# A change to a kernel

A Trainium2 kernel in raw Bass for eight cores. Each change is traced through the code before it is run; then its result is given, and at the end why.

## The inputs

The reference program's inputs, by name, type and shape, before any split over the cores:

~~~text
x: float32 [32, 64, 128]
ctx_1024: float32 [32, 64, 128]
mask_BxS2_bk0: bool [32, 64]
L0_attn_in_proj_w: float32 [128, 512]
L0_attn_conv_w: float32 [256, 1, 3]
L0_attn_conv_b: float32 [256]
L0_attn_x_proj_w: float32 [256, 288]
L0_attn_dt_proj_w: float32 [256, 256]
L0_attn_dt_proj_b: float32 [256]
L0_attn_out_proj_w: float32 [256, 128]
L0_attn_A_log: float32 [256, 16]
L0_attn_D_param: float32 [256]
L0_xattn_Wq: float32 [128, 1024]
L0_xattn_Wkv: float32 [128, 2048]
L0_xattn_Wo: float32 [1024, 128]
L0_xattn_bo: float32 [128]
L0_ffn_gate_w: float32 [128, 8]
L0_ffn_gate_up_w: float32 [8, 128, 512]
L0_ffn_down_w: float32 [8, 256, 128]
L1_attn_Wqkv: float32 [128, 384]
L1_attn_bqkv: float32 [384]
L1_attn_Wproj: float32 [128, 128]
L1_attn_bproj: float32 [128]
L1_xattn_Wq: float32 [128, 128]
L1_xattn_bq: float32 [128]
L1_xattn_Wk: float32 [128, 128]
L1_xattn_bk: float32 [128]
L1_xattn_Wv: float32 [128, 128]
L1_xattn_bv: float32 [128]
L1_xattn_Wo: float32 [128, 128]
L1_xattn_bo: float32 [128]
L1_ffn_Wr: float32 [128, 8]
L1_ffn_br: float32 [8]
L1_ffn_W1: float32 [8, 128, 512]
L1_ffn_b1: float32 [8, 512]
L1_ffn_W2: float32 [8, 512, 128]
L1_ffn_b2: float32 [8, 128]
~~~

## The kernel

This version passes the check below. Parts that the changes do not touch are left out, as marked.

~~~python
from contextlib import ExitStack
import numpy as np
import concourse.bass as bass
from concourse import mybir
F32 = mybir.dt.float32
BF16 = mybir.dt.bfloat16
U8 = mybir.dt.uint8
U32 = mybir.dt.uint32
ALU = mybir.AluOpType
ACT = mybir.ActivationFunctionType
AX = mybir.AxisListType
P = 128
NCORES = 8
BATCH, S, D = 32, 64, 128
GB = BATCH // NCORES
T = GB * S
NP = T // P
HEADS = 16
HP = HEADS // 2
DI = 2 * D
NC = DI // P
N = 16
E = 8
F0, F1 = 256, 512
C0, C1 = F0 // P, F1 // P
HD = D // HEADS
QUAD = 32
HQ = QUAD // HD
NQ = P // QUAD
LN_EPS = 1e-5
NEG = -float(np.finfo(np.float32).max)
FAR = 1e28
PAIR = 2
STEPS = N // PAIR
RING = 3
BANKS = 4
ONES = 6
K_IDENT = 0
K_CAUSAL = K_IDENT + P
K_CAUSAL9 = K_CAUSAL + S
K_COS = K_CAUSAL9 + S
K_SIN = K_COS + S
K_HEAD = K_SIN + S
K_SEL = K_HEAD + HQ
K_IOTA = K_SEL + 2 * N
K_HALF = K_IOTA + E
K_ALL = K_HALF + NP
# ... lines 48 to 64 left out
PACKS = {
# ... lines 66 to 72 left out
    "attn1": (("w_qkv1", 3 * D), ("w_sw1", 2 * D), ("b_qk1", 2), ("b_sw1", 2), ("bv1", D), ("w_p1", D), ("bo1", D)),
    "moe1": (("w_r1", E), ("br1", E), ("b_1", E * C1), ("w_1", E * F1), ("w_2", E * C1 * D)),
}
STREAMS = NP
GATE_SLOT = 4
def bank_slot(m, e):
    return e + 1 if m == 1 and e >= GATE_SLOT else e
def experts(t, m):
    steps = []
    for i in range(E + 2):
        if i < E:
            steps.append(("up", t, m, i))
        if i == 0:
            steps.append(("route", t, m))
        if 1 <= i <= E:
            steps.append(("act", t, m, i - 1))
        if i == 1:
            steps.append(("gates", t, m))
        if m == 1 and i == GATE_SLOT - 1:
            steps.append(("expert_bias", t))
        if i >= 2:
            steps.append(("down", t, m, i - 2))
    return steps
def scan(t):
    steps = [("spread", t, 0), ("spread", t, 1)]
    for s in range(STEPS):
        steps += [("decay", t, s), ("scan", t, s), ("weigh", t, s), ("add", t, s)]
        if s % 2 == 0:
            steps.append(("copy_c", t, s // 2))
        elif s // 2 + 2 < STEPS // 2:
            steps.append(("spread", t, s // 2 + 2))
    return steps
def attention(t, k):
    inner = [("mask1", t, k), ("max1", t, k), ("probs", t, k), ("values1", t, k), ("turn_out", t, k), ("out1", t, k)]
    return [("scores1", t, k), *inner, ("stats", t, 3 + k), ("norm", t, 3 + k)]
def program(t):
    steps = []
    if t == 1:
        steps += [("keys0", t, u) for u in range(HP // 2)] + [("values_c", t, i) for i in range(2 * NP)] + [("context", t, k) for k in range(2)]
    steps += scan(t) + [("gate_y", t), ("mix", t), ("stats", t, 1), ("norm", t, 1)]
    steps += [("queries0", t), ("scores0", t), ("add_mask", t), ("max0", t), ("shift0", t), ("sum0", t), ("probs", t, 0), ("values0", t), ("out0", t)]
    steps += [("stats", t, 2), ("norm", t, 2)] + experts(t, 0) + [("stats", t, 3), ("norm", t, 3)]
    steps += [("project1", t), ("rotate", t, 1), ("rotate", t, 0)] + attention(t, 1) + [("queries_x", t)] + attention(t, 2) + experts(t, 1)
    return steps
TURNS = {
    "tensor": (
        1, 2, 1, 2, 4, 1, 2, 3, 2, 2, 2, 1, 1, 2, 2, 5, 1, 8, 3, 1, 1, 1, 3, 1, 4, 1, 1, 2,
        1, 1, 1, 2, 2, 2, 3, 2, 1, 1, 1, 5, 2, 2, 1, 3, 4, 1, 3, 3, 1, 1, 1, 1, 2, 1, 8, 1,
        2, 1, 1, 1, 1, 1, 3, 1, 1, 4, 1, 12, 1, 1, 1, 1),
    "scalar": (
        1, 1, 2, 1, 4, 1, 5, 6, 1, 2, 1, 6, 1, 1, 1, 1, 1, 1, 1, 1, 5, 2, 1, 1, 1, 3, 2, 4,
        1, 1, 3, 1, 2, 2, 2, 2, 6, 1, 2, 1, 1, 4, 1, 2, 1, 2, 1, 4),
    "gpsimd": (
        8, 1, 1, 1, 1, 8, 1, 1, 1, 1, 1, 1, 2, 1, 1, 2, 3, 2, 1, 3, 1),
    "vector": (
# ... lines 128 to 131 left out
WARM = {
    ("gate_y", 0): 3,
    ("norm", 0, 2): 3,
    ("norm", 0, 5): 1,
    ("norm", 1, 1): 5,
    ("norm", 1, 3): 3,
    ("norm", 1, 4): 2,
    ("out0", 0): 4,
    ("out1", 0, 1): 2,
    ("out1", 0, 2): 2,
    ("out1", 1, 1): 5,
    ("queries0", 0): 2,
    ("queries_x", 0): 2,
    ("queries_x", 1): 2,
    ("scores0", 1): 2,
    ("scores1", 0, 1): 3,
    ("scores1", 0, 2): 2,
    ("scores1", 1, 1): 12,
    ("turn_out", 0, 1): 3,
    ("turn_out", 1, 1): 1,
    ("up", 0, 1, 0): 2,
    ("values0", 0): 3,
    ("values1", 0, 1): 2,
    ("values1", 1, 1): 5,
}
WARM_START, WARM_NORM, WARM_CONV, WARM_DT = 13, 3, 5, 0
WARM_COLUMNS = 512
WARM_BANK = {"gate_y": 2, "queries0": 2, "scores0": 0, "probs": 2, "values0": 0, "out0": 2, "up": 0, "project1": 0, "scores1": 1, "values1": 2,
             "turn_out": 3, "out1": 0, "queries_x": 0}
def run(engine, parts):
    mine = [[step for step in program(t) if step[0] in parts] for t in range(STREAMS)]
    for turn, count in enumerate(TURNS[engine]):
        t = turn % STREAMS
        for name, *args in mine[t][:count]:
            if "keep_warm" in parts:
                parts["keep_warm"](name, *args)
            parts[name](*args)
        del mine[t][:count]
    assert not any(mine), (engine, mine)
def build(nc, a, out):
    with ExitStack() as ctx:
        def sb(name, shape, dt=F32):
            return ctx.enter_context(nc.sbuf_tensor(name, shape, dt))
        def signal(name):
            return ctx.enter_context(nc.semaphore(name))
        def signals(names):
            return [signal(n) for n in names.split()]
        def by_stream(names):
            return [[signal(f"{n}{t}") for t in range(STREAMS)] for n in names.split()]
        packs, w = {}, {}
        for pack_name, parts in PACKS.items():
            packs[pack_name] = sb(f"pack_{pack_name}", [P, sum(n for _, n in parts)])
# ... lines 184 to 212 left out
        a_exp = sb("a_exp", [P, NC, N])
        sel = sb("sel", [96, 2 * N], BF16)
        early = sb("early", [P, 4, NC, T])
        u_conv, d_raw, dt_z, dt_e = (early[:, i] for i in range(4))
        late = sb("late", [P, 2, NC, T])
        delta, du = (late[:, i] for i in range(2))
        u_act, gate_act, y_sum = (sb(n, [P, NC, T]) for n in ("u_act", "gate_act", "y_sum"))
        bc_split, bc_mid = sb("bc_split", [96, T], BF16), sb("bc_mid", [96, T], BF16)
        bc_res = sb("bc_res", [96, T])
        decay = sb("decay", [P, RING, PAIR, NC, P])
        swept = sb("swept", [P, 2, RING, PAIR, NC, P])
        state, weighed = (swept[:, i] for i in range(2))
        c_copy = sb("c_copy", [P, 2, 2 * PAIR, P])
        mask_in, bias0 = sb("mask_in", [P, T], U8), sb("bias0", [P, T])
        QT, KT = (sb(n, [P, HP, T]) for n in ("QT", "KT"))
# ... lines 228 to 230 left out
        row_max, row_sum = sb("row_max", [P, NP, HEADS]), sb("row_sum", [P, NP, HEADS])
        probsT = sb("probsT", [P, NP, HP, P])
        q1, kT1 = ([sb(f"{n}{k}", [P, T]) for k in range(2)] for n in ("q1_", "kT1_"))
        Kx = [sb(f"Kx{k}", [P, GB, HQ, S]) for k in range(2)]
        V1 = [sb(f"V1_{k}", [P, GB, HP, 2, HD + 1]) for k in range(2)]
        rot = late.rearrange("p k c (t i) -> p t k c i", t=NP)
        O1 = sb("O1", [P, NP, D])
        O1T = sb("O1T", [P, T])
        logits = sb("logits", [P, NP, E])
        top, top_at = sb("top", [P, NP, 8]), sb("top_at", [P, NP, 8], U32)
        top_atf, top_e, top_w = sb("top_atf", [P, NP, 2]), sb("top_e", [P, NP]), sb("top_w", [P, NP, 2])
        pick = sb("pick", [P, NP, 2, E])
        gate = sb("gate", [P, NP, E])
        gateT = sb("gateT", [E, T])
        gated = sb("gated", [P, NP, RING, C0 * P])
        hidden = swept.rearrange("p k r i c t -> p (k r i c t)").rearrange("p (t r c i) -> p t r c i", t=NP, r=RING, c=C1)
        ps = ctx.enter_context(nc.psum_tensor("ps", [P, 8, 512], F32))
        loaded = {n: signal(f"{n}_loaded") for n in PACKS}
        x_loaded, ctx_loaded, mask_loaded, b2_loaded, x_stored = signals("x_loaded ctx_loaded mask_loaded b2_loaded x_stored")
        var_ready, rstd_ready, xn_ready, xnT_done, xT_ready, biased = by_stream("var_ready rstd_ready xn_ready xnT_done xT_ready biased")
        ctxT_done, ctxT_ready, a_exp_ready, setup, ones_set = signals("ctxT_done ctxT_ready a_exp_ready setup ones_set")
        inproj_done, conv_mid, conv_done, u_ready, gate_ready = signals("inproj_done conv_mid conv_done u_ready gate_ready")
        bc_done, xd_done, split_ready, draw_ready, dt_done, z_ready = signals("bc_done xd_done split_ready draw_ready dt_done z_ready")
        nz_ready, e_ready, ln_ready, delta_ready = signals("nz_ready e_ready ln_ready delta_ready")
        bc_spread, c_copied, decay_ready, bu_done, scan_done, hc_done, y_added = by_stream(
            "bc_spread c_copied decay_ready bu_done scan_done hc_done y_added")
        yg_ready, mamba_done, x_mixed = by_stream("yg_ready mamba_done x_mixed")
        k0_done, k0_ready, v0_done, v0_ready, bias0_ready = signals("k0_done k0_ready v0_done v0_ready bias0_ready")
        kx_done, vx_done, kx_lin, kx_wide, vx_ready = signals("kx_done vx_done kx_lin kx_wide vx_ready")
        q0_done, q0_ready, s_done, max_ready, shifted, exp_done, sum_ready, normed = by_stream(
            "q0_done q0_ready s_done max_ready shifted exp_done sum_ready normed")
        pT_done, pT_ready, o_done, o_ready, o1T_done, o1T_ready, attn_done = by_stream("pT_done pT_ready o_done o_ready o1T_done o1T_ready attn_done")
        k1_done, q1_done, v1_done, q1_ready, k1_wide, v1_ready = by_stream("k1_done q1_done v1_done q1_ready k1_wide v1_ready")
        route_done, route_read, top_ready, tope_ready, gate_w = by_stream("route_done route_read top_ready tope_ready gate_w")
        up_done, tanh_done, h0_done, h1_act, h1_dve, down_done, acc_done = by_stream("up_done tanh_done h0_done h1_act h1_dve down_done acc_done")
        gateT_done, gateT_ready, b2_done, b2_added = by_stream("gateT_done gateT_ready b2_done b2_added")
        dve_step = signal("dve_step")
        warm = sb("warm", [P, WARM_COLUMNS], BF16)
        warm_ready = signal("warm_ready")
        block = ctx.enter_context(nc.Block())
        def bank(b, n=512):
            return ps[:, b, 0:n]
        def at(t, i, n=512):
            return ps[:, BANKS * t + i, 0:n]
        def banks(t, i):
            b = BANKS * t + i
            return ps[:, b:b + 2, :].rearrange("p k f -> p (k f)")
        def cols(t):
            return slice(t * P, (t + 1) * P)
        def norm_bank(l):
            return 3 if l == 2 else 1
        def probs_bank(k):
            return 2 if k == 0 else 0
        @block.sync
        def _(sp):
            def load(group):
                sp.dma_start(packs[group][:], a[group]).then_inc(loaded[group], 16)
# ... lines 288 to 304 left out
        def _(pe):
            def mm(out_ap, lhsT, rhs, start=True, stop=True):
                return pe.matmul(out_ap, lhsT, rhs, start=start, stop=stop)
            def fill(out_ap, count):
                for _ in range(count):
                    mm(out_ap, warm[:, 0:P], warm[:])
            def keep_warm(name, t, *args):
                count = WARM.get((name, t, *args), 0)
                if count:
                    fill(at(t, norm_bank(args[0]) if name == "norm" else WARM_BANK[name]), count)
            def norm(t, l):
                pe.wait_ge(xn_ready[t], l + 1)
                pe.transpose(at(t, norm_bank(l), P), xn[:, t, :], ident).then_inc(xnT_done[t], 1)
            def in_proj():
                for t in range(STREAMS):
                    pe.wait_ge(xT_ready[t], 1)
                for m in range(2 * NC):
                    ins = mm(ps[:, 2 + m // NC, (m % NC) * T:(m % NC + 1) * T], w_in[:, m * P:(m + 1) * P], xT[:])
                    if m % NC == NC - 1:
                        ins.then_inc(inproj_done, 1)
            def x_proj():
                pe.wait_ge(u_ready, NC)
                for m in range(NC):
                    for c in range(NC):
                        ins = mm(ps[:, 1, m * T:(m + 1) * T], w_xd[:, c, m * P:(m + 1) * P], u_act[:, c, :], c == 0, c == NC - 1)
                ins.then_inc(xd_done, 1)
                for c in range(NC):
                    ins = mm(ps[0:96, 0, 0:T], w_xbc[:, c, :], u_act[:, c, :], c == 0, c == NC - 1)
                ins.then_inc(bc_done, 1)
            def dt_proj():
                pe.wait_ge(draw_ready, 1)
                for m in range(NC):
                    for c in range(NC):
                        ins = mm(ps[:, 2, m * T:(m + 1) * T], w_dt[:, c, m * P:(m + 1) * P], d_raw[:, c, :], c == 0, c == NC - 1)
                ins.then_inc(dt_done, 1)
            def turn_ctx():
                pe.wait_ge(ctx_loaded, 16)
                for t in range(STREAMS):
                    ins = pe.transpose(ps[:, 4, t * P:(t + 1) * P], ctx_in[:, t, :], ident)
                ins.then_inc(ctxT_done, 1)
            def keys0(_, u):
                if u == 0:
                    pe.wait_ge(loaded["keys0"], 16)
                    pe.wait_ge(ctxT_ready, 1)
                if u >= 3:
                    pe.wait_ge(k0_ready, u - 2)
                for h in range(2):
                    hp = 2 * u + h
                    ins = mm(ps[:, 5 + u % 3, h * T:(h + 1) * T], w_kv0[:, hp * P:(hp + 1) * P], ctxT[:])
                ins.then_inc(k0_done, 1)
            def values_of_context(_, i):
                t, half = divmod(i, 2)
                pe.wait_ge(k0_ready, min(HP // 2, HP // 2 + i - 2))
                if i >= 3:
                    pe.wait_ge(v0_ready, i - 2)
                mm(bank(5 + (HP // 2 + i) % 3), ctxT[:, cols(t)], w_kv0[:, HP * P + half * 512:HP * P + (half + 1) * 512]).then_inc(v0_done, 1)
            def project_values(b, src, w_qkv, batches):
                w_v = w_qkv[:, 2 * D:].rearrange("p (h e d) -> p e h d", e=2, d=HD)
                for i, g in enumerate(batches):
                    for e in range(2):
                        ins = mm(ps[e * S:(e + 1) * S, b, i * S:(i + 1) * S], src[:, g * S:(g + 1) * S], w_v[:, e])
                return ins
            def context(t, k):
                if k == 0:
                    pe.wait_ge(loaded["attnx"], 16)
                    pe.wait_ge(v0_ready, 2 * NP)
                    mm(ps[:, 4, 0:T], w_qkvx[:, D:2 * D], ctxT[:]).then_inc(kx_done, 1)
                else:
                    project_values(5, ctxT, w_qkvx, range(GB)).then_inc(vx_done, 1)
            def spread(t, g):
                if g == 0 and t == 0:
                    pe.wait_ge(split_ready, 1)
                    pe.wait_ge(z_ready, NC)
                    pe.wait_ge(draw_ready, 1)
                if g == 0 and t == 1:
                    pe.wait_ge(kx_wide, 1)
                    pe.wait_ge(vx_ready, 1)
                if g >= 2:
                    pe.wait_ge(bu_done[t], 2 * (g - 1))
                for i in range(2 * PAIR):
                    n = 2 * PAIR * g + i
                    mm(at(t, g % 2)[:, i * P:(i + 1) * P], sel[:, n:n + 1].to_broadcast([96, P]), bc_split[:, cols(t)])
                if g >= 1:
                    pe.wait_ge(c_copied[t], g)
                for i in range(2 * PAIR):
                    n = N + 2 * PAIR * g + i
                    ins = mm(at(t, 2)[:, i * P:(i + 1) * P], sel[:, n:n + 1].to_broadcast([96, P]), bc_split[:, cols(t)])
                ins.then_inc(bc_spread[t], 1)
            def add_states(t, s):
                pe.wait_ge(hc_done[t], s + 1)
                for i in range(PAIR):
                    ins = mm(at(t, 3, NC * P), ident, weighed[:, s % RING, i].rearrange("p c t -> p (c t)"), s == 0 and i == 0,
                             s == STEPS - 1 and i == PAIR - 1)
                ins.then_inc(y_added[t], 1)
            def gate_y(t):
                pe.wait_ge(yg_ready[t], 1)
                for c in range(NC):
                    ins = mm(at(t, 2, D), y_sum[:, c, cols(t)], w_out[:, c, :], c == 0, c == NC - 1)
                ins.then_inc(mamba_done[t], 1)
            def queries0(t):
                pe.wait_ge(loaded["attn0"], 16)
                pe.wait_ge(xT_ready[t], 2)
                for u in range(2):
                    for h in range(HP // 2):
                        hp = u * HP // 2 + h
                        ins = mm(at(t, 2 + u)[:, h * P:(h + 1) * P], w_q0[:, hp * P:(hp + 1) * P], xT[:, cols(t)])
                    ins.then_inc(q0_done[t], 1)
            def scores0(t):
                pe.wait_ge(q0_ready[t], 2)
                pe.wait_ge(k0_ready, HP // 2)
                s_ps = banks(t, 0)
                for h in range(HP):
                    for s in range(2):
                        g = 2 * t + s
                        c = (2 * h + s) * S
                        for e in range(2):
                            r = slice(e * S, (e + 1) * S)
                            ins = mm(s_ps[r, c:c + S], QT[r, h, g * S:(g + 1) * S], KT[r, h, g * S:(g + 1) * S])
                ins.then_inc(s_done[t], 1)
            def probs(t, k):
                if k == 0:
                    pe.wait_ge(normed[t], 1)
                else:
                    pe.wait_ge(exp_done[t], k + 1)
                p_ps = banks(t, probs_bank(k))
                for h in range(HP):
                    ins = pe.transpose(p_ps[:, h * P:(h + 1) * P], scores[:, t, h * P:(h + 1) * P], ident)
                ins.then_inc(pT_done[t], 1)
            def values0(t):
                pe.wait_ge(pT_ready[t], 1)
                pe.wait_ge(v0_ready, 2 * NP)
                for h in range(HP):
                    for e in range(2):
                        for s in range(2):
                            r = slice(s * S, (s + 1) * S)
                            ins = mm(at(t, s)[e * S:(e + 1) * S, h * S:(h + 1) * S],
                                     V0[r, t, h * P + e * S:h * P + (e + 1) * S], probsT[r, t, h, e * S:(e + 1) * S])
                ins.then_inc(o_done[t], 1)
            def out0(t):
                pe.wait_ge(o_ready[t], 1)
                for h in range(HP):
                    ins = mm(at(t, 2, D), OT0[:, h, cols(t)], w_o0[:, h, :], h == 0, h == HP - 1)
                ins.then_inc(attn_done[t], 1)
            def project1(t):
                pe.wait_ge(loaded["attn1"], 16)
                pe.wait_ge(xT_ready[t], 4)
                for c, b, done in ((1, 0, k1_done), (0, 2, q1_done)):
                    mm(at(t, b, P), w_qkv1[:, c * D:(c + 1) * D], xT[:, cols(t)])
                    mm(at(t, b)[:, P:2 * P], w_sw1[:, c * D:(c + 1) * D], xT[:, cols(t)]).then_inc(done[t], 1)
                project_values(BANKS * t + 3, xT, w_qkv1, (2 * t, 2 * t + 1)).then_inc(v1_done[t], 1)
            def queries_x(t):
                pe.wait_ge(xT_ready[t], 5)
                mm(at(t, 0, P), w_qkvx[:, 0:D], xT[:, cols(t)]).then_inc(q1_done[t], 1)
            def scores1(t, k):
                pe.wait_ge(q1_ready[t], k)
                if k == 1:
# ... lines 461 to 470 left out
                ins.then_inc(s_done[t], 1)
            def values1(t, k):
                pe.wait_ge(pT_ready[t], k + 1)
                pe.wait_ge(vx_ready, 1)
                f = 2 * (HD + 1)
                for h in range(HP):
                    for s in range(2):
                        ins = mm(at(t, 2)[s * S:(s + 1) * S, h * f:(h + 1) * f], probsT[:, t, h, s * S:(s + 1) * S],
                                 V1[k - 1][:, 2 * t + s, h].rearrange("p e f -> p (e f)"))
                ins.then_inc(o_done[t], 1)
            def turn_out(t, k):
                pe.wait_ge(o_ready[t], k + 1)
                pe.transpose(at(t, 3, P), O1[:, t], ident).then_inc(o1T_done[t], 1)
            def out1(t, k):
                pe.wait_ge(o1T_ready[t], k)
                mm(at(t, 0, D), O1T[:, cols(t)], w[("w_p1", "w_px")[k - 1]]).then_inc(attn_done[t], 1)
            def route(t, m):
                mm(at(t, 3, E), xT[:, cols(t)], w[("w_r0", "w_r1")[m]]).then_inc(route_done[t], 1)
            def slot_free(t, m, slot):
                if slot < RING:
                    pe.wait_ge(xT_ready[t], (3, 6)[m])
                elif m == 0:
                    pe.wait_ge(h0_done[t], slot - RING + 1)
                elif slot - RING == GATE_SLOT:
                    pe.wait_ge(b2_added[t], 1)
                else:
                    e = slot - RING - (slot - RING > GATE_SLOT)
                    pe.wait_ge((h1_act, h1_dve)[e % 2][t], e // 2 + 1)
            def up(t, m, e):
                if e == 0:
                    pe.wait_ge(loaded[("moe0", "moe1")[m]], 16)
                slot = bank_slot(m, e)
                slot_free(t, m, slot)
                w_up = (w_gu, w_1)[m]
                for c in range(4):
                    ins = mm(at(t, slot % RING)[:, c * P:(c + 1) * P], w_up[:, e, c * P:(c + 1) * P], xT[:, cols(t)])
                ins.then_inc(up_done[t], 1)
            def expert_bias(t):
                slot_free(t, 1, GATE_SLOT)
                b = GATE_SLOT % RING
                pe.wait_ge(b2_loaded, 16)
                pe.wait_ge(gate_w[t], 2)
                pe.transpose(at(t, b, P)[0:E], gate[:, t, :], ident).then_inc(gateT_done[t], 1)
                pe.wait_ge(gateT_ready[t], 1)
                mm(at(t, b)[:, P:2 * P], gateT[:, cols(t)], b_2[:]).then_inc(b2_done[t], 1)
            def down(t, m, e):
                if m == 0:
                    pe.wait_ge(h0_done[t], e + 1)
                else:
                    pe.wait_ge((h1_act, h1_dve)[e % 2][t], e // 2 + 1)
                if e == 0:
                    pe.wait_ge(route_read[t], m + 1)
                else:
                    pe.wait_ge(acc_done[t], m * E + e)
                chunks, w_d = ((C0, w_dn), (C1, w_2))[m]
                for c in range(chunks):
                    ins = mm(at(t, 3, D), hidden[:, t, e % RING, c, :], w_d[:, e, c, :], c == 0, c == chunks - 1)
                ins.then_inc(down_done[t], 1)
            pe.wait_ge(warm_ready, 1)
# ... lines 530 to 540 left out
            dt_proj()
            run("tensor", {"keep_warm": keep_warm, "spread": spread, "add": add_states, "keys0": keys0, "values_c": values_of_context, "context": context, "gate_y": gate_y, "norm": norm, "queries0": queries0,
                 "scores0": scores0, "probs": probs, "values0": values0, "out0": out0, "project1": project1, "queries_x": queries_x,
                 "scores1": scores1, "values1": values1, "turn_out": turn_out, "out1": out1, "route": route, "up": up, "down": down,
                 "expert_bias": expert_bias})
        @block.scalar
        def _(act):
            def norm(t, l):
                act.wait_ge(xnT_done[t], l + 1)
                act.copy(xT[:, cols(t)], at(t, norm_bank(l), P)).then_inc(xT_ready[t], 1)
            def copy_keys0(_, u):
                act.wait_ge(k0_done, u + 1)
                act.copy(KT[:, 2 * u:2 * u + 2, :].rearrange("p h t -> p (h t)"), bank(5 + u % 3)).then_inc(k0_ready, 1)
            def decays(t, s):
                if s >= RING:
                    act.wait_ge(scan_done[t], s - RING + 1)
                elif t == 1:
                    act.wait_ge(scan_done[0], STEPS)
                for i in range(PAIR):
                    for c in range(NC):
                        n = PAIR * s + i
                        ins = act.activation(decay[:, s % RING, i, c, :], delta[:, c, cols(t)], ACT.Exp, scale=a_neg[:, c, n:n + 1])
                ins.then_inc(decay_ready[t], 1)
            def copy_c(t, g):
                if t == 0:
                    return
                act.wait_ge(bc_spread[t], g + 1)
                if g >= 2:
                    act.wait_ge(hc_done[t], 2 * (g - 1))
                else:
                    act.wait_ge(hc_done[0], STEPS)
                act.copy(c_copy[:, g % 2].rearrange("p i t -> p (i t)"), at(t, 2)).then_inc(c_copied[t], 1)
            def queries0(t):
                for u in range(2):
                    act.wait_ge(q0_done[t], u + 1)
                    act.mul(QT[:, u * HP // 2:(u + 1) * HP // 2, cols(t)], at(t, 2 + u).rearrange("p (h i) -> p h i", i=P), 0.125).then_inc(q0_ready[t], 1)
            def exps(t, k):
                act.wait_ge(shifted[t], k + 1)
                act.activation(scores[:, t, :], scores[:, t, :], ACT.Exp).then_inc(exp_done[t], 1)
            def probs(t, k):
                act.wait_ge(pT_done[t], k + 1)
                act.copy(probsT[:, t].rearrange("p h q -> p (h q)"), banks(t, probs_bank(k))).then_inc(pT_ready[t], 1)
            def values0(t):
                act.wait_ge(o_done[t], 1)
                act.copy(OT0[:, :, cols(t)].rearrange("p h (s i) -> p s h i", s=2),
                         ps[:, BANKS * t:BANKS * t + 2, :].rearrange("p s (h i) -> p s h i", h=HP)).then_inc(o_ready[t], 1)
            def turn_out(t, k):
                act.wait_ge(o1T_done[t], k)
                act.copy(O1T[:, cols(t)], at(t, 3, P)).then_inc(o1T_ready[t], 1)
            def queries_x(t):
                act.wait_ge(q1_done[t], 2)
                act.activation(q1[1][:, cols(t)], at(t, 0, P), ACT.Identity, bias=w["b_qkx"][:, 0:1]).then_inc(q1_ready[t], 1)
            def gates(t, m):
                act.wait_ge(top_ready[t], m + 1)
                act.activation(top_e[:, t:t + 1], top_e[:, t:t + 1], ACT.Exp).then_inc(tope_ready[t], 1)
            def up(t, m, e):
                if m == 1 and e % 2 == 1:
                    return
                act.wait_ge(up_done[t], m * E + e + 1)
                if m == 0:
                    if e >= RING:
                        act.wait_ge(h0_done[t], e - RING + 1)
                    act.activation(gated[:, t, e % RING, :], at(t, e % RING, C0 * P), ACT.Tanh, scale=0.5).then_inc(tanh_done[t], 1)
                else:
                    if e >= RING:
                        act.wait_ge(down_done[t], E + e - RING + 1)
# ... lines 607 to 610 left out
            def expert_bias(t):
                act.wait_ge(gateT_done[t], 1)
                act.copy(gateT[:, cols(t)], at(t, GATE_SLOT % RING, P)[0:E]).then_inc(gateT_ready[t], 1)
            for t in range(STREAMS):
                norm(t, 0)
# ... lines 616 to 627 left out
            act.wait_ge(xd_done, 1)
            act.copy(d_raw.rearrange("p c t -> p (c t)"), bank(1)).then_inc(draw_ready, 1)
            act.wait_ge(ctxT_done, 1)
            act.copy(ctxT[:], ps[:, 4, 0:T]).then_inc(ctxT_ready, 1)
            act.wait_ge(dt_done, 1)
            for c in range(NC):
# ... lines 634 to 644 left out
        def _(pool):
            def stats_root(t, l):
                pool.wait_ge(var_ready[t], l + 1)
                pool.tensor_tensor(rstd[:, t:t + 1], var_eps[:, t:t + 1], kc[:, K_HALF + t:K_HALF + t + 1], ALU.pow).then_inc(rstd_ready[t], 1)
            def norm(t, l):
                if l in (1, 3, 4):
                    x, bias, name = {1: (x_mix, "bo0", "attn0"), 3: (x_res, "bo1", "attn1"), 4: (x_res, "box", "attnx")}[l]
                    pool.wait_ge(xn_ready[t], l + 1)
                    pool.wait_ge(loaded[name], 16)
                    pool.tensor_tensor(x[:, t, :], x[:, t, :], w[bias], ALU.add).then_inc(biased[t], 1)
            def weigh(t, s):
                pool.wait_ge(scan_done[t], s + 1)
                pool.wait_ge(c_copied[t], s // 2 + 1)
                if s >= RING:
                    pool.wait_ge(y_added[t], s - RING + 1)
                elif t == 1:
                    pool.wait_ge(y_added[0], STEPS)
                c_rows = c_copy[:, s // 2 % 2, s % 2 * PAIR:(s % 2 + 1) * PAIR].unsqueeze(2).to_broadcast([P, PAIR, NC, P])
                pool.tensor_tensor(weighed[:, s % RING], state[:, s % RING], c_rows, ALU.mult).then_inc(hc_done[t], 1)
            def sum0(t):
                pool.wait_ge(sum_ready[t], 1)
                v = scores[:, t, :].rearrange("p (r j) -> p r j", j=S)
                pool.tensor_tensor(v, v, row_sum[:, t, :].unsqueeze(2).to_broadcast([P, HEADS, S]), ALU.mult).then_inc(normed[t], 1)
            def max1(t, k):
                pool.wait_ge(max_ready[t], k)
                v = scores[:, t, :].rearrange("p (r j) -> p r j", j=S)
                pool.tensor_tensor(v, v, row_max[:, t, :].unsqueeze(2).to_broadcast([P, HEADS, S]), ALU.subtract).then_inc(shifted[t], 1)
            for k in range(2):
                pool.memset(V1[k][:], 0.0).then_inc(ones_set, 1)
# ... lines 674 to 677 left out
            pool.wait_ge(loaded["first"], 16)
            for t in range(STREAMS):
                stats_root(t, 0)
            run("gpsimd", {"stats": stats_root, "norm": norm, "weigh": weigh, "sum0": sum0, "max1": max1})
        @block.vector
        def _(dve):
            steps = [0]
            def link(ins):
                steps[0] += 1
                ins.then_inc(dve_step, 1)
                dve.wait_ge(dve_step, steps[0])
            def stats_of(t, l):
                src = (x_in, x_mix)[l] if l < 2 else x_res
                if l == 3:
                    dve.wait_ge(acc_done[t], E)
                link(dve.bn_stats(stats[:, t, :], src[:, t, :]))
                link(dve.bn_aggr(mean_var[:, t, :], stats[:, t, :]))
                dve.tensor_scalar(var_eps[:, t:t + 1], mean_var[:, t, 1:2], LN_EPS, None, ALU.add).then_inc(var_ready[t], 1)
            def norm(t, l):
                src = (x_in, x_mix)[l] if l < 2 else x_res
                dve.wait_ge(rstd_ready[t], l + 1)
                dve.tensor_scalar(xn[:, t, :], src[:, t, :], mean_var[:, t, 0:1], rstd[:, t:t + 1], ALU.subtract, ALU.mult).then_inc(xn_ready[t], 1)
            def scan_step(t, s):
                if s % 2 == 0:
                    dve.wait_ge(bc_spread[t], s // 2 + 1)
                    if t == 0:
                        if s >= 4:
                            dve.wait_ge(hc_done[t], s - 2)
                        dve.tensor_copy(c_copy[:, s // 2 % 2].rearrange("p i t -> p (i t)"), at(t, 2)).then_inc(c_copied[t], 1)
                if s >= RING:
                    dve.wait_ge(hc_done[t], s - RING + 1)
                elif t == 1:
                    dve.wait_ge(hc_done[0], STEPS)
                b_rows = at(t, s // 2 % 2)[:, s % 2 * PAIR * P:(s % 2 + 1) * PAIR * P].rearrange("p (i t) -> p i t", i=PAIR)
                dve.tensor_tensor(state[:, s % RING], du[:, :, cols(t)].unsqueeze(1).to_broadcast([P, PAIR, NC, P]),
                                  b_rows.unsqueeze(2).to_broadcast([P, PAIR, NC, P]), ALU.mult).then_inc(bu_done[t], 1)
                dve.wait_ge(bu_done[t], s + 1)
                dve.wait_ge(decay_ready[t], s + 1)
                flat = state[:, s % RING].rearrange("p i c t -> p (i c t)")
                dve.tensor_tensor_scan(flat, decay[:, s % RING].rearrange("p i c t -> p (i c t)"), flat, 0.0, ALU.mult, ALU.add).then_inc(scan_done[t], 1)
            def context(t, k):
                if k == 0:
                    dve.wait_ge(loaded["attnx"], 16)
                    dve.wait_ge(kx_done, 1)
                    dve.tensor_scalar(kT1[1][:], ps[:, 4, 0:T], w["b_qkx"][:, 1:2], None, ALU.add).then_inc(kx_lin, 1)
                    dve.wait_ge(mask_loaded, 16)
                    link(dve.tensor_scalar(bias0[:], mask_in[:], -NEG, NEG, ALU.mult, ALU.add))
                    b3 = bias0[:].rearrange("p (b j) -> p b j", b=GB)
                    dve.tensor_tensor(b3, b3, kc[:, K_CAUSAL:K_CAUSAL9].unsqueeze(1).to_broadcast([P, GB, S]), ALU.min).then_inc(bias0_ready, 1)
                    dve.wait_ge(kx_lin, 1)
                    widen(1, range(GB)).then_inc(kx_wide, 1)
                else:
                    dve.wait_ge(vx_done, 1)
                    add_values(1, 5, range(GB)).then_inc(vx_ready, 1)
            def widen(k, batches):
                b = slice(batches[0], batches[-1] + 1)
                n = len(batches)
                heads = kc[:, K_HEAD:K_SEL].unsqueeze(1).unsqueeze(3).to_broadcast([P, n, HQ, S])
                keys = kT1[k][:].rearrange("p (b j) -> p b j", b=GB)[:, b].unsqueeze(2).to_broadcast([P, n, HQ, S])
                return dve.tensor_tensor(Kx[k][:, b], keys, heads, ALU.mult)
            def add_values(k, b, batches):
                dve.wait_ge(ones_set, ONES)
                g = slice(batches[0], batches[-1] + 1)
                n = len(batches)
                for e in range(2):
                    r = slice(e * S, (e + 1) * S)
                    bias = w[("bv1", "bvx")[k]][r].rearrange("p (h e d) -> p e h d", h=HP, e=2)[:, e].unsqueeze(1).to_broadcast([S, n, HP, HD])
                    ins = dve.tensor_tensor(V1[k][r, g, :, e, 0:HD], ps[r, b, 0:n * S].rearrange("p (b h d) -> p b h d", b=n, h=HP), bias, ALU.add)
                return ins
            def gate_y(t):
                dve.wait_ge(y_added[t], STEPS)
                y = y_sum[:, :, cols(t)]
                link(dve.tensor_tensor(y, y, at(t, 3, NC * P).rearrange("p (c t) -> p c t", c=NC), ALU.add))
                dve.wait_ge(gate_ready, 1)
                dve.tensor_tensor(y, y, gate_act[:, :, cols(t)], ALU.mult).then_inc(yg_ready[t], 1)
            def mix(t):
                dve.wait_ge(mamba_done[t], 1)
                dve.tensor_tensor(x_mix[:, t, :], x_in[:, t, :], at(t, 2, D), ALU.add).then_inc(x_mixed[t], 1)
                dve.wait_ge(x_mixed[t], 1)
            def rows_of(t):
                return scores[:, t, :].rearrange("p (r j) -> p r j", j=S)
            def add_mask(t):
                dve.wait_ge(s_done[t], 1)
                dve.wait_ge(bias0_ready, 1)
                bias = bias0[:, cols(t)].unsqueeze(1).to_broadcast([P, HP, P])
                link(dve.tensor_tensor(scores[:, t, :].rearrange("p (h j) -> p h j", h=HP), banks(t, 0).rearrange("p (h j) -> p h j", h=HP), bias, ALU.add))
            def max0(t):
                link(dve.reduce_max(row_max[:, t, :], rows_of(t), AX.X))
            def shift0(t):
                dve.tensor_tensor(rows_of(t), rows_of(t), row_max[:, t, :].unsqueeze(2).to_broadcast([P, HEADS, S]), ALU.subtract).then_inc(shifted[t], 1)
            def sum0(t):
                dve.wait_ge(exp_done[t], 1)
                link(dve.reduce_sum(row_sum[:, t, :], rows_of(t), AX.X))
                dve.reciprocal(row_sum[:, t, :], row_sum[:, t, :]).then_inc(sum_ready[t], 1)
            def out0(t):
                dve.wait_ge(attn_done[t], 1)
                dve.wait_ge(biased[t], 1)
                link(dve.tensor_tensor(x_res[:, t, :], x_mix[:, t, :], at(t, 2, D), ALU.add))
# ... lines 776 to 792 left out
            def mask1(t, k):
                dve.wait_ge(s_done[t], k + 1)
                column = K_CAUSAL if k == 1 else K_CAUSAL9
                bias = kc[:, column:column + S].unsqueeze(1).unsqueeze(1).to_broadcast([P, NQ, HQ, S])
                s_ps = ps[:, BANKS * t:BANKS * (t + 1), 0:HQ * S].rearrange("p q (h j) -> p q h j", j=S)
                link(dve.tensor_tensor(rows_of(t).rearrange("p (q h) j -> p q h j", q=NQ), s_ps, bias, ALU.add))
            def max1(t, k):
                dve.reduce_max(row_max[:, t, :], rows_of(t), AX.X).then_inc(max_ready[t], 1)
            def values1(t, k):
                dve.wait_ge(o_done[t], k + 1)
                o_ps = at(t, 2, HEADS * (HD + 1)).rearrange("p (h f) -> p h f", h=HEADS)
                link(dve.reciprocal(row_sum[:, t, :], o_ps[:, :, HD]))
                dve.tensor_tensor(O1[:, t].rearrange("p (h d) -> p h d", h=HEADS), o_ps[:, :, 0:HD],
                                  row_sum[:, t, :].unsqueeze(2).to_broadcast([P, HEADS, HD]), ALU.mult).then_inc(o_ready[t], 1)
            def out1(t, k):
                dve.wait_ge(attn_done[t], k + 1)
                dve.wait_ge(biased[t], k + 1)
                link(dve.tensor_tensor(x_res[:, t, :], x_res[:, t, :], at(t, 0, D), ALU.add))
            def route(t, m):
                dve.wait_ge(route_done[t], m + 1)
                if m == 0:
                    ins = dve.tensor_copy(logits[:, t, :], at(t, 3, E))
                else:
                    ins = dve.tensor_tensor(logits[:, t, :], at(t, 3, E), w["br1"], ALU.add)
                ins.then_inc(route_read[t], 1)
                dve.wait_ge(route_read[t], m + 1)
                link(dve.max(top[:, t, :], logits[:, t, :]))
                dve.tensor_tensor(top_e[:, t:t + 1], top[:, t, 1:2], top[:, t, 0:1], ALU.subtract).then_inc(top_ready[t], 1)
                link(dve.max_index(top_at[:, t, :], top[:, t, :], logits[:, t, :]))
                link(dve.tensor_copy(top_atf[:, t, :], top_at[:, t, 0:2]))
            def gates(t, m):
                iota = kc[:, K_IOTA:K_HALF]
                for r in range(2):
                    dve.tensor_tensor(pick[:, t, r, :], iota, top_atf[:, t, r:r + 1].to_broadcast([P, E]), ALU.is_equal)
                dve.wait_ge(tope_ready[t], m + 1)
                link(dve.tensor_scalar(top_w[:, t, 1:2], top_e[:, t:t + 1], 1.0, 2.0 if m == 0 else 1.0, ALU.add, ALU.mult))
                link(dve.reciprocal(top_w[:, t, 0:1], top_w[:, t, 1:2]))
                link(dve.tensor_tensor(top_w[:, t, 1:2], top_w[:, t, 0:1], top_e[:, t:t + 1], ALU.mult))
                link(dve.tensor_tensor(pick[:, t], pick[:, t], top_w[:, t, :].unsqueeze(2).to_broadcast([P, 2, E]), ALU.mult))
                dve.tensor_tensor(gate[:, t, :], pick[:, t, 0, :], pick[:, t, 1, :], ALU.add).then_inc(gate_w[t], 1)
            def act_of_expert(t, m, e):
                if m == 0:
# ... lines 835 to 839 left out
                    dve.tensor_tensor(hidden[:, t, e % RING, 0:C0, :].rearrange("p c t -> p (c t)"), g, at(t, e % RING)[:, C0 * P:2 * C0 * P],
                                      ALU.mult).then_inc(h0_done[t], 1)
                elif e % 2 == 1:
                    dve.wait_ge(up_done[t], E + e + 1)
# ... lines 844 to 849 left out
            def expert_bias(t):
                dve.wait_ge(b2_done[t], 1)
                dve.wait_ge(acc_done[t], E + GATE_SLOT - 3)
                ins = dve.tensor_tensor(x_res[:, t, :], x_res[:, t, :], at(t, GATE_SLOT % RING)[:, P:2 * P], ALU.add)
                ins.then_inc(b2_added[t], 1)
                dve.wait_ge(b2_added[t], 1)
            def down(t, m, e):
                dve.wait_ge(down_done[t], m * E + e + 1)
                if e == 0:
                    dve.wait_ge(gate_w[t], m + 1)
                else:
                    dve.wait_ge(acc_done[t], m * E + e)
                dve.scalar_tensor_tensor(x_res[:, t, :], at(t, 3, D), gate[:, t, e:e + 1], x_res[:, t, :], ALU.mult, ALU.add).then_inc(acc_done[t], 1)
            def values_of_context(_, i):
                t, half = divmod(i, 2)
                dve.wait_ge(v0_done, i + 1)
                dve.tensor_copy(V0[:, t, half * 512:(half + 1) * 512], bank(5 + (HP // 2 + i) % 3)).then_inc(v0_ready, 1)
# ... lines 867 to 875 left out
            for c in range(NC):
                u = u_conv[:, c, :].rearrange("p (b t) -> p b t", b=GB)
                raw = ps[:, 2, c * T:(c + 1) * T].rearrange("p (b t) -> p b t", b=GB)
                link(dve.scalar_tensor_tensor(u[:, :, 1:S], raw[:, :, 0:S - 1], w_conv[:, c, 0:1], u[:, :, 1:S], ALU.mult, ALU.add))
                dve.scalar_tensor_tensor(u[:, :, 0:S - 1], raw[:, :, 1:S], w_conv[:, c, 2:3], u[:, :, 0:S - 1], ALU.mult, ALU.add).then_inc(conv_done, 1)
            dve.wait_ge(loaded["mamba"], 16)
            dve.wait_ge(u_ready, NC)
# ... lines 883 to 888 left out
            link(dve.tensor_copy(bc_mid[64:96, :], bc_res[64:96, :]))
            dve.tensor_tensor(bc_split[64:96, :], bc_res[64:96, :], bc_mid[64:96, :], ALU.subtract).then_inc(split_ready, 1)
            dve.wait_ge(z_ready, NC)
            dve.scalar_tensor_tensor(dt_e, dt_z, -1.0, dt_z, ALU.mult, ALU.min).then_inc(nz_ready, 1)
            dve.wait_ge(ln_ready, 1)
            link(dve.scalar_tensor_tensor(delta, dt_z, 0.0, dt_e, ALU.max, ALU.add))
            link(dve.tensor_tensor(du, delta, u_act[:], ALU.mult))
            dve.memset(delta.rearrange("p c (b t) -> p (c b) t", t=S)[:, :, 0:1], FAR).then_inc(delta_ready, 1)
            dve.wait_ge(a_exp_ready, NC)
            dve.tensor_scalar(a_neg, a_exp[:], -1.0, None, ALU.mult).then_inc(setup, 1)
            run("vector", {"scan": scan_step, "values_c": values_of_context, "context": context, "gate_y": gate_y, "mix": mix, "stats": stats_of, "norm": norm, "add_mask": add_mask, "max0": max0,
                 "shift0": shift0, "sum0": sum0, "out0": out0, "rotate": rotate, "mask1": mask1, "max1": max1, "values1": values1, "out1": out1,
                 "route": route, "gates": gates, "act": act_of_expert, "expert_bias": expert_bias, "down": down})
def pack(v):
    def rows(x):
        return x.reshape(-1, P, x.shape[-1]).transpose(1, 0, 2).reshape(P, -1)
    def column(x):
        return x.reshape(-1, P).T
    def by_expert(x):
        return x.reshape(E, -1, P, x.shape[-1]).transpose(2, 0, 1, 3).reshape(P, -1)
    def repeat(x):
        return np.broadcast_to(x.reshape(1, -1), (P, x.size))
    def swap(x):
        return x.reshape(x.shape[:-1] + (-1, 2))[..., ::-1].reshape(x.shape)
# ... lines 913 to 933 left out
def tiles(x):
    return np.ascontiguousarray(x.reshape(NP, 2, S, D).transpose(1, 2, 0, 3).reshape(P, NP, D))
def kernel(**inputs):
# ... lines 937 to 946 left out
    aps = {name[3:]: nc.dram_tensor(name, x.shape, mybir.dt.from_np(x.dtype), kind="ExternalInput").ap() for name, x in in_maps[0].items()}
    out = nc.dram_tensor("out_x", (P, NP, D), F32, kind="ExternalOutput").ap()
# ... lines 949 to 953 left out
~~~

## The check

Each version is built for the chip and then run in the instruction-level simulator with its race detector on. The run must end, and the outputs must be finite and agree with the reference within bounds. A version can fail by a data race, a semaphore race, a deadlock, NaN or inf, wrong values, a read of memory that it has not written, or a refusal by the build. The simulator fills memory that was never written with NaN and refuses most reads of bytes that still belong to an earlier tile.

## Change 1, to the kernel above

~~~diff
--- before.py
+++ after.py
@@ -94,13 +94,14 @@
             steps.append(("down", t, m, i - 2))
     return steps
 def scan(t):
-    steps = [("spread", t, 0), ("spread", t, 1)]
+    steps = [("spread", t, 0)]
     for s in range(STEPS):
-        steps += [("decay", t, s), ("scan", t, s), ("weigh", t, s), ("add", t, s)]
+        steps += [("decay", t, s)]
         if s % 2 == 0:
             steps.append(("copy_c", t, s // 2))
-        elif s // 2 + 2 < STEPS // 2:
-            steps.append(("spread", t, s // 2 + 2))
+            if s // 2 + 1 < STEPS // 2:
+                steps.append(("spread", t, s // 2 + 1))
+        steps += [("scan", t, s), ("weigh", t, s), ("add", t, s)]
     return steps
 def attention(t, k):
     inner = [("mask1", t, k), ("max1", t, k), ("probs", t, k), ("values1", t, k), ("turn_out", t, k), ("out1", t, k)]
@@ -156,7 +157,7 @@
 }
 WARM_START, WARM_NORM, WARM_CONV, WARM_DT = 13, 3, 5, 0
 WARM_COLUMNS = 512
-WARM_BANK = {"gate_y": 2, "queries0": 2, "scores0": 0, "probs": 2, "values0": 0, "out0": 2, "up": 0, "project1": 0, "scores1": 1, "values1": 2,
+WARM_BANK = {"gate_y": 0, "queries0": 2, "scores0": 0, "probs": 2, "values0": 0, "out0": 2, "up": 0, "project1": 0, "scores1": 1, "values1": 2,
              "turn_out": 3, "out1": 0, "queries_x": 0}
 def run(engine, parts):
     mine = [[step for step in program(t) if step[0] in parts] for t in range(STREAMS)]
@@ -252,8 +253,8 @@
         inproj_done, conv_mid, conv_done, u_ready, gate_ready = signals("inproj_done conv_mid conv_done u_ready gate_ready")
         bc_done, xd_done, split_ready, draw_ready, dt_done, z_ready = signals("bc_done xd_done split_ready draw_ready dt_done z_ready")
         nz_ready, e_ready, ln_ready, delta_ready = signals("nz_ready e_ready ln_ready delta_ready")
-        bc_spread, c_copied, decay_ready, bu_done, scan_done, hc_done, y_added = by_stream(
-            "bc_spread c_copied decay_ready bu_done scan_done hc_done y_added")
+        b_spread, c_spread, c_copied, decay_ready, bu_done, scan_done, hc_done, y_added = by_stream(
+            "b_spread c_spread c_copied decay_ready bu_done scan_done hc_done y_added")
         yg_ready, mamba_done, x_mixed = by_stream("yg_ready mamba_done x_mixed")
         k0_done, k0_ready, v0_done, v0_ready, bias0_ready = signals("k0_done k0_ready v0_done v0_ready bias0_ready")
         kx_done, vx_done, kx_lin, kx_wide, vx_ready = signals("kx_done vx_done kx_lin kx_wide vx_ready")
@@ -379,17 +380,18 @@
                 if g == 0 and t == 1:
                     pe.wait_ge(kx_wide, 1)
                     pe.wait_ge(vx_ready, 1)
-                if g >= 2:
-                    pe.wait_ge(bu_done[t], 2 * (g - 1))
+                if g >= 1:
+                    pe.wait_ge(bu_done[t], 2 * g)
                 for i in range(2 * PAIR):
                     n = 2 * PAIR * g + i
-                    mm(at(t, g % 2)[:, i * P:(i + 1) * P], sel[:, n:n + 1].to_broadcast([96, P]), bc_split[:, cols(t)])
+                    ins = mm(at(t, 0)[:, i * P:(i + 1) * P], sel[:, n:n + 1].to_broadcast([96, P]), bc_split[:, cols(t)])
+                ins.then_inc(b_spread[t], 1)
                 if g >= 1:
                     pe.wait_ge(c_copied[t], g)
                 for i in range(2 * PAIR):
                     n = N + 2 * PAIR * g + i
-                    ins = mm(at(t, 2)[:, i * P:(i + 1) * P], sel[:, n:n + 1].to_broadcast([96, P]), bc_split[:, cols(t)])
-                ins.then_inc(bc_spread[t], 1)
+                    ins = mm(at(t, 1)[:, i * P:(i + 1) * P], sel[:, n:n + 1].to_broadcast([96, P]), bc_split[:, cols(t)])
+                ins.then_inc(c_spread[t], 1)
             def add_states(t, s):
                 pe.wait_ge(hc_done[t], s + 1)
                 for i in range(PAIR):
@@ -562,14 +564,12 @@
                         ins = act.activation(decay[:, s % RING, i, c, :], delta[:, c, cols(t)], ACT.Exp, scale=a_neg[:, c, n:n + 1])
                 ins.then_inc(decay_ready[t], 1)
             def copy_c(t, g):
-                if t == 0:
-                    return
-                act.wait_ge(bc_spread[t], g + 1)
+                act.wait_ge(c_spread[t], g + 1)
                 if g >= 2:
                     act.wait_ge(hc_done[t], 2 * (g - 1))
-                else:
+                elif t == 1:
                     act.wait_ge(hc_done[0], STEPS)
-                act.copy(c_copy[:, g % 2].rearrange("p i t -> p (i t)"), at(t, 2)).then_inc(c_copied[t], 1)
+                act.copy(c_copy[:, g % 2].rearrange("p i t -> p (i t)"), at(t, 1)).then_inc(c_copied[t], 1)
             def queries0(t):
                 for u in range(2):
                     act.wait_ge(q0_done[t], u + 1)
@@ -699,22 +699,20 @@
                 dve.tensor_scalar(xn[:, t, :], src[:, t, :], mean_var[:, t, 0:1], rstd[:, t:t + 1], ALU.subtract, ALU.mult).then_inc(xn_ready[t], 1)
             def scan_step(t, s):
                 if s % 2 == 0:
-                    dve.wait_ge(bc_spread[t], s // 2 + 1)
-                    if t == 0:
-                        if s >= 4:
-                            dve.wait_ge(hc_done[t], s - 2)
-                        dve.tensor_copy(c_copy[:, s // 2 % 2].rearrange("p i t -> p (i t)"), at(t, 2)).then_inc(c_copied[t], 1)
+                    dve.wait_ge(b_spread[t], s // 2 + 1)
+                if s >= 1:
+                    dve.wait_ge(scan_done[t], s)
+                b_rows = at(t, 0)[:, s % 2 * PAIR * P:(s % 2 + 1) * PAIR * P].rearrange("p (i t) -> p i t", i=PAIR)
+                dve.tensor_tensor(at(t, 2).rearrange("p (i c t) -> p i c t", i=PAIR, c=NC), du[:, :, cols(t)].unsqueeze(1).to_broadcast([P, PAIR, NC, P]),
+                                  b_rows.unsqueeze(2).to_broadcast([P, PAIR, NC, P]), ALU.mult).then_inc(bu_done[t], 1)
                 if s >= RING:
                     dve.wait_ge(hc_done[t], s - RING + 1)
                 elif t == 1:
                     dve.wait_ge(hc_done[0], STEPS)
-                b_rows = at(t, s // 2 % 2)[:, s % 2 * PAIR * P:(s % 2 + 1) * PAIR * P].rearrange("p (i t) -> p i t", i=PAIR)
-                dve.tensor_tensor(state[:, s % RING], du[:, :, cols(t)].unsqueeze(1).to_broadcast([P, PAIR, NC, P]),
-                                  b_rows.unsqueeze(2).to_broadcast([P, PAIR, NC, P]), ALU.mult).then_inc(bu_done[t], 1)
                 dve.wait_ge(bu_done[t], s + 1)
                 dve.wait_ge(decay_ready[t], s + 1)
-                flat = state[:, s % RING].rearrange("p i c t -> p (i c t)")
-                dve.tensor_tensor_scan(flat, decay[:, s % RING].rearrange("p i c t -> p (i c t)"), flat, 0.0, ALU.mult, ALU.add).then_inc(scan_done[t], 1)
+                dve.tensor_tensor_scan(state[:, s % RING].rearrange("p i c t -> p (i c t)"), decay[:, s % RING].rearrange("p i c t -> p (i c t)"), at(t, 2),
+                                       0.0, ALU.mult, ALU.add).then_inc(scan_done[t], 1)
             def context(t, k):
                 if k == 0:
                     dve.wait_ge(loaded["attnx"], 16)
~~~

### Trace

1. The hunks in diff order.
 - `scan(t)`: `spread` g+1 now follows `copy_c` g; `scan`, `weigh` and `add` follow it.
 - `WARM_BANK["gate_y"]`: 2 becomes 0.
 - Semaphores: `bc_spread` splits into `b_spread` and `c_spread`.
 - PE `spread`: B goes to `at(t, 0)`, C to `at(t, 1)`; the wait is `bu_done >= 2g` for g >= 1.
 - ACT `copy_c`: runs for both streams and reads bank 1.
 - DVE `scan_step`: no copy of C; the product goes to PSUM `at(t, 2)`, and the scan reads it there and writes `state`.

2. Step counts against `TURNS`. Per stream there were spreads 0, 1, 2 (s=1) and 3 (s=3). Now they are 0, then 1, 2, 3 at s=0, 2, 4. PE order old and new: sp0, sp1, add0, add1, sp2, add2, add3, sp3, add4 to add7. ACT order: decay0, copy_c0, decay1, decay2, copy_c1 and so on in both. Counts and per-engine orders are identical, so `assert not any(mine)` holds.

3. Semaphore names. The unpack has eight names on each side. All printed uses of `bc_spread` are replaced. `c_copied[0]` used to rise on DVE and now rises on ACT only; `b_spread` and `c_spread` each have one PE incrementer. Two semaphores per stream replace one. No wait has two competing sources.

4. Operand legality. The product reads `du` (SBUF) and B (PSUM) and writes fp32 PSUM; the scan reads `decay` (SBUF) and bank 2 (PSUM). The Trainium skill's PSUM page allows a VectorE instruction one PSUM tensor input and 4-byte writes; each has exactly one. Shape: PAIR*NC*P = 2*2*128 = 512 fp32, 2048 bytes, one bank. Step s reads columns s%2*256 to +256, which hold n = 2s and 2s+1, as written by `2 * PAIR * g + i`. Legal and correctly indexed.

5. Is bank 0 overwritten while DVE still reads it? Spread 1 waits `bu_done >= 2`: steps 0 and 1 have read. Spread 2 waits 4, spread 3 waits 6. DVE waits `b_spread >= s // 2 + 1` on even steps, and odd steps follow. Closed both ways by these waits.

6. Bank 1. Spread g waits `c_copied >= g` before writing C; ACT waits `c_spread >= g + 1`. `c_copy` slot g%2: g=2 waits `hc_done >= 2`, meaning weighs 0 and 1 have finished with slot 0; g=3 waits 4. For t=1, g<2 waits `hc_done[0] >= 8`. For t=0, g<2 is first use. `weigh` waits `c_copied >= s//2 + 1`. Closed.

7. Bank 2. Step s waits `scan_done >= s` before overwriting, so s=1 waits 1 and s=7 waits 7; the scan waits `bu_done >= s + 1`. First use, t=0: the previous occupant is the dt projection, read by ACT; DVE's own `dve.wait_ge(z_ready, NC)` precedes `run`. First use, t=1, bank 6: keys u=1 (ACT; PE waits `k0_ready >= 2` before value 0) and values 0 and 3, read by DVE and counted in `v0_ready`, which PE requires at 4 before `context`, whose `kx_done` DVE awaits. Ordered.

8. First use of the spread banks. t=0: bank 0 was read for `split_ready`, bank 1 for `draw_ready`, both awaited. t=1: bank 4 held kx, closed by `kx_wide`; bank 5 held vx, closed by `vx_ready`.

9. `state` ring. The product no longer writes it; the scan does, after `hc_done >= s - 2` for s >= 3 (s=3 waits 1, s=7 waits 5), or `hc_done[0] >= 8` for t=1. That wait now stands between product and scan, still before the write. Closed.

10. Bank 2 at the end. PE `gate_y` writes `at(t, 2)` after add7, which waited `hc_done >= 8`, hence `scan_done >= 8`: the last scan has read. The warm fill into bank 0 (t=0, count 3) comes after the same add7, so product 7 has read bank 0. Norm 1 writes bank 1 after all four C copies, by the same chain.

11. Does the stronger spread wait close a cycle, stream 0? PE turns: sp0; k0,k1; sp1; k2,k3; add0,add1,sp2,add2; v0; add3,sp3; v1 to v3. ACT: decay0; key 0; copy_c0,decay1; key 1; decay2,copy_c1,decay3,decay4; key 2; copy_c2 onward. sp1 needs product 1, hence scan 0 and decay0, and C copy 0, which follows key 0, already issued by PE. sp2 needs product 3, hence scan 2 and decay2, which follows key 1. sp3 needs product 5, hence scan 4, decay4 and `hc_done >= 2`; its C half needs copy_c2, after key 2. v2 needs `k0_ready` 4, after copy_c3 and decay7, which need sp3 and scan 4 only. No cycle here.

12. Stream 1. PE: sp0; gate_y of 0; sp1,add0; norm and queries0 of 0; add1,sp2,add2,add3,sp3; scores0 of 0. ACT: key 3, decay0, copy_c0, decay1, decay2, copy_c1; norm of 0; decay3,decay4; queries0 of 0; copy_c2. sp1 precedes the norm on PE, so copy_c1 is fed first. sp3 needs decay4, before queries0 on ACT, and copy_c2, after queries0, whose matmuls precede. No cycle.

13. Does DVE's order fit? Its `TURNS` tuple is left out. v0 now stands behind product 3 (formerly scan 2 through `hc_done` 3), v1 behind product 5 (formerly DVE's C copy at the start of step 4), and stream 0's scores behind stream 1's product 5. A DVE order placing `values_c` 0 directly after scan 2, or `values_c` 1 directly after scan 3 or 4, would hang. The printed lines show no such placement, so this stays open and is not counted as a finding.

14. Values. Product, scan and reset by FAR are the same arithmetic; only the holding place changed. `start=True` matmuls overwrite bank 0 and 1, and bank 3 keeps the accumulation alone, so its bits are not cleared by the spreads.

15. Forecast. The riskiest new access is the product in single bank 2, rewritten every step; `dve.wait_ge(scan_done[t], s)` closes it, and `bu_done >= 2g` closes the single B bank. The remaining risk is a hang through the unseen vector turns. A pass is expected.

Verdict before the run: it passes the check (chance of passing: 77 in 100).

### Result

The version passed the check.

## Why change 1 passed

A near version failed with a data race:

~~~text
RaceCondition: Single-core race (core 0)
WRITE(ps) without proper synchronization with prior op READ(ps) which is DVE instruction #28, but this WRITE is only synchronized with DVE instructions through #27.
Prior Instruction I-1588 : DVE TensorScalarPtr wait:S[decay_ready0]>=1 out=[dt.float32@swept_set:[[3072, 128], [1, 512]]] in=[dt.float32@decay_set:[[1536, 128], [1, 512]], 0, dt.float32@ps_set+1024:[[4096, 128], [1, 512]]] op0=AluOpType.mult reverse0=False op1=AluOpType.add reverse1=False apply_transpose=False is_tensor_scalar_addr=False is_scalar_tensor_tensor=True is_tensor_tensor_scan=True negate_second_output=False  update:S[scan_done0]++1
[cut]
~~~

From that version to this one:

~~~diff
--- before.py
+++ after.py
@@ -701,4 +701,6 @@
                 if s % 2 == 0:
                     dve.wait_ge(b_spread[t], s // 2 + 1)
+                if s >= 1:
+                    dve.wait_ge(scan_done[t], s)
                 b_rows = at(t, 0)[:, s % 2 * PAIR * P:(s % 2 + 1) * PAIR * P].rearrange("p (i t) -> p i t", i=PAIR)
                 dve.tensor_tensor(at(t, 2).rearrange("p (i c t) -> p i c t", i=PAIR, c=NC), du[:, :, cols(t)].unsqueeze(1).to_broadcast([P, PAIR, NC, P]),
~~~

The change moves the du-times-B product from the ring `state[:, s % RING]` into one PSUM bank, `at(t, 2)`, which every step rewrites and the scan of the same step reads. The place most likely to break is therefore the product of step s+1 overwriting the bank while the scan of step s still reads it, both on DVE.

The near version differs only by lacking `if s >= 1:` / `dve.wait_ge(scan_done[t], s)`. Its message names the prior op: the scan with `ps_set+1024` (bank 2 of stream 0) as input, `state` as output, updating `scan_done0`. The message cuts off before naming the WRITE(ps), but the printed code leaves only the product of step 1. The scan's wait `decay_ready0>=1` makes it the scan of step 0. Only the products and, after all eight scans, PE's steps from `gate_y` on write that bank later. Any product after step 1 follows DVE's wait `bu_done >= 2`, which covers an instruction later than #28. That write was ordered only through DVE instruction #27, while the scan is #28.

The rule comes from the message: program order on DVE does not count as an order, and a wait or an explicit drain must cover the earlier read. In this version step 1 waits `scan_done >= 1` and step 7 waits 7, so each rewrite follows the previous scan's completion. The kernel before the change needed no such wait: consecutive products went to different slots of `state`, and slot reuse after RING steps was held by `hc_done`, which Pool raises only after `scan_done`.

On a chip. No chip run of this version is shown, and a pass in the simulator leaves that open.

The trace in hindsight. The forecast was right. Step 7 decided it: it found the rewrite of bank 2 and the `scan_done` wait that orders it, and step 15 named that same access as the riskiest. In step 11 the clause "v2 needs `k0_ready` 4, after copy_c3 and decay7" holds: with i=2, `min(HP // 2, HP // 2 + i - 2)` gives 4, and key 3's copy opens ACT's fourth stream-1 turn, of six steps, after stream 0's turns of 1, 2, 4 and 5 steps, which end at decay7. The "only" in "which need sp3 and scan 4 only" is too strong: copy_c3 also waits `hc_done >= 4`, hence weigh 3, which needs scan 3, copy_c1 and add0. Scan 3 precedes scan 4, and copy_c1 and add0 stand earlier on ACT and PE, so the conclusion of no cycle is unaffected. Step 13 rested on the left-out vector `TURNS`; the pass settles that no placement there hangs, and likewise the space and semaphore totals left unprinted.

To carry over. When a per-step intermediate moves from a ring of slots into a single buffer, check that each rewrite is ordered by a wait or an explicit drain after the previous step's reader, even when writer and reader share the DVE queue.
